# Rescheduling DMA traffic across the attention, Wo, gate/up and down phases: later weight combinations, delayed stores, shared raw-operand pool, earlier prefetch

A Trainium2 kernel in Tile, reviewed for correctness before it was run.

## The reference

~~~python
import numpy as np
import jax
import jax.numpy as jnp
def _softmax(x, axis=-1):
    return jax.nn.softmax(x, axis=axis)
def _gelu(x):
    return jax.nn.gelu(x, approximate=True)
def _silu(x):
    return jax.nn.silu(x)
def _sigmoid(x):
    return jax.nn.sigmoid(x)
def _layernorm(x, axis=-1, eps=1e-05):
    m = jnp.mean(x, axis=axis, keepdims=True)
    v = jnp.var(x, axis=axis, keepdims=True)
    return (x - m) / jnp.sqrt(v + eps)
def _scatter_add(tgt, idx, src, axis=0):
    return tgt.at[idx].add(src)
def _segment_sum(src, seg, n):
    return jax.ops.segment_sum(src, seg, n)
kernel_name = 'mk_seq_postln_d1_jaxref_r4_a90ee1'
def setup_inputs(seed: int=0):
    np.random.seed(seed)
    _w = jnp.asarray
    def _L0_attn_setup():
        import jax, jax.numpy as jnp
        import numpy as np
        B, S, DM = (2, 512, 512)
        H, KVH, HD = (16, 4, 128)
        REP = H // KVH
        ROPE_BASE = 10000.0
        EPS = 1e-06
        def _rope_tables(seq_len, dim):
            inv_freq = 1.0 / ROPE_BASE ** (jnp.arange(0, dim, 2, dtype=jnp.float32) / dim)
            t = jnp.arange(seq_len, dtype=jnp.float32)
            freqs = jnp.outer(t, inv_freq)
            emb = jnp.concatenate([freqs, freqs], -1)
            return (jnp.cos(emb), jnp.sin(emb))
        def _rotate_half(x):
            d = x.shape[-1] // 2
            return jnp.concatenate([-x[..., d:], x[..., :d]], axis=-1)
        key = jax.random.key(seed)
        k0, k1, k2, k3, k4 = jax.random.split(key, 5)
        w = lambda k, o, i: jax.random.normal(k, (o, i), jnp.float32) * (1.0 / np.sqrt(i))
        return {'x': jax.random.normal(k0, (B, S, DM), jnp.float32), 'Wq': w(k1, H * HD, DM), 'Wk': w(k2, KVH * HD, DM), 'Wv': w(k3, KVH * HD, DM), 'Wo': w(k4, DM, H * HD)}
    _L0_attn_in = _L0_attn_setup()
    def _L0_ffn_setup():
        import jax, jax.numpy as jnp
        import numpy as np
        HIDDEN = 512
        INTER = 2048
        SCALE = 64.0
        def fwht(x):
            orig_shape = x.shape
            n = orig_shape[-1]
            x = x.reshape(-1, n)
            h = 1
            while h < n:
                x = x.reshape(-1, n // (2 * h), 2, h)
                a, b = (x[:, :, 0, :], x[:, :, 1, :])
                x = jnp.stack([a + b, a - b], axis=2).reshape(-1, n)
                h *= 2
            return (x / jnp.sqrt(jnp.asarray(n, x.dtype))).reshape(orig_shape)
        key = jax.random.key(seed)
        ks = jax.random.split(key, 8)
        inp = jax.random.normal(ks[0], (4, 512, HIDDEN), dtype=jnp.float32)
        SU_ug = jnp.where(jax.random.bernoulli(ks[1], 0.5, (HIDDEN,)), 1.0, -1.0).astype(jnp.float32)
        SU_dp = jnp.where(jax.random.bernoulli(ks[2], 0.5, (INTER,)), 1.0, -1.0).astype(jnp.float32)
        Wscale_ug = jax.random.uniform(ks[3], (2 * INTER,), jnp.float32, 0.5, 1.5)
        Wscale_dp = jax.random.uniform(ks[4], (HIDDEN,), jnp.float32, 0.5, 1.5)
        W_up = jax.random.normal(ks[5], (INTER, HIDDEN), dtype=jnp.float32) * 0.02
        W_gate = jax.random.normal(ks[6], (INTER, HIDDEN), dtype=jnp.float32) * 0.02
        W_down = jax.random.normal(ks[7], (HIDDEN, INTER), dtype=jnp.float32) * 0.02
        return {'input': inp, 'SU_ug': SU_ug, 'SU_dp': SU_dp, 'Wscale_ug': Wscale_ug, 'Wscale_dp': Wscale_dp, 'W_up': W_up, 'W_gate': W_gate, 'W_down': W_down}
    _L0_ffn_in = _L0_ffn_setup()
    _d = {'L0_attn_x': _L0_attn_in['x'], 'L0_attn_Wq': _L0_attn_in['Wq'], 'L0_attn_Wk': _L0_attn_in['Wk'], 'L0_attn_Wv': _L0_attn_in['Wv'], 'L0_attn_Wo': _L0_attn_in['Wo'], 'L0_ffn_SU_ug': _L0_ffn_in['SU_ug'], 'L0_ffn_SU_dp': _L0_ffn_in['SU_dp'], 'L0_ffn_Wscale_ug': _L0_ffn_in['Wscale_ug'], 'L0_ffn_Wscale_dp': _L0_ffn_in['Wscale_dp'], 'L0_ffn_W_up': _L0_ffn_in['W_up'], 'L0_ffn_W_gate': _L0_ffn_in['W_gate'], 'L0_ffn_W_down': _L0_ffn_in['W_down']}
    _x0 = _d['L0_attn_x']
    _d['L0_attn_x'] = jax.random.normal(jax.random.fold_in(jax.random.key(seed), 1), (1, 4096, 512), dtype=_x0.dtype)
    del _x0
    return _d
def reference(L0_attn_x, L0_attn_Wq, L0_attn_Wk, L0_attn_Wv, L0_attn_Wo, L0_ffn_SU_ug, L0_ffn_SU_dp, L0_ffn_Wscale_ug, L0_ffn_Wscale_dp, L0_ffn_W_up, L0_ffn_W_gate, L0_ffn_W_down):
    def _L0_attn_ref(x, Wq, Wk, Wv, Wo):
        import jax, jax.numpy as jnp
        import numpy as np
        B, S, DM = (2, 512, 512)
        H, KVH, HD = (16, 4, 128)
        REP = H // KVH
        ROPE_BASE = 10000.0
        EPS = 1e-06
        def _rope_tables(seq_len, dim):
            inv_freq = 1.0 / ROPE_BASE ** (jnp.arange(0, dim, 2, dtype=jnp.float32) / dim)
            t = jnp.arange(seq_len, dtype=jnp.float32)
            freqs = jnp.outer(t, inv_freq)
            emb = jnp.concatenate([freqs, freqs], -1)
            return (jnp.cos(emb), jnp.sin(emb))
        def _rotate_half(x):
            d = x.shape[-1] // 2
            return jnp.concatenate([-x[..., d:], x[..., :d]], axis=-1)
        bsz, seq_len, _ = x.shape
        q = (x @ Wq.T).reshape(bsz, seq_len, H, HD).transpose(0, 2, 1, 3)
        k = (x @ Wk.T).reshape(bsz, seq_len, KVH, HD).transpose(0, 2, 1, 3)
        v = (x @ Wv.T).reshape(bsz, seq_len, KVH, HD).transpose(0, 2, 1, 3)
        cos, sin = _rope_tables(seq_len, HD)
        cos, sin = (cos[None, None], sin[None, None])
        q = q * cos + _rotate_half(q) * sin
        k = k * cos + _rotate_half(k) * sin
        k = jnp.repeat(k, REP, axis=1)
        v = jnp.repeat(v, REP, axis=1)
        qf = jax.nn.elu(q) + 1.0
        kf = jax.nn.elu(k) + 1.0
        qf_t = qf.transpose(2, 0, 1, 3)
        kf_t = kf.transpose(2, 0, 1, 3)
        v_t = v.transpose(2, 0, 1, 3)
        def step(carry, inp):
            state, z = carry
            q_s, k_s, v_s = inp
            state = state + k_s[..., :, None] * v_s[..., None, :]
            z = z + k_s
            num = jnp.einsum('bhe,bhed->bhd', q_s, state)
            den = jnp.einsum('bhe,bhe->bh', q_s, z)[..., None] + EPS
            return ((state, z), num / den)
        init = (jnp.zeros((bsz, H, HD, HD), x.dtype), jnp.zeros((bsz, H, HD), x.dtype))
        _, out = jax.lax.scan(step, init, (qf_t, kf_t, v_t))
        out = out.transpose(1, 0, 2, 3).reshape(bsz, seq_len, H * HD)
        return out @ Wo.T
    def _L0_ffn_ref(input, SU_ug, SU_dp, Wscale_ug, Wscale_dp, W_up, W_gate, W_down):
        import jax, jax.numpy as jnp
        import numpy as np
        HIDDEN = 512
        INTER = 2048
        SCALE = 64.0
        def fwht(x):
            orig_shape = x.shape
            n = orig_shape[-1]
            x = x.reshape(-1, n)
            h = 1
            while h < n:
                x = x.reshape(-1, n // (2 * h), 2, h)
                a, b = (x[:, :, 0, :], x[:, :, 1, :])
                x = jnp.stack([a + b, a - b], axis=2).reshape(-1, n)
                h *= 2
            return (x / jnp.sqrt(jnp.asarray(n, x.dtype))).reshape(orig_shape)
        n = SU_ug.shape[0]
        x = input.reshape(-1, n)
        x = fwht(x * SU_ug) / SCALE
        x_up = x @ W_up.T * (Wscale_ug[:INTER] * SCALE)
        x_gate = x @ W_gate.T * (Wscale_ug[INTER:] * SCALE)
        x = jax.nn.silu(x_gate) * x_up
        x = fwht(x * SU_dp) / SCALE
        x = x @ W_down.T * (Wscale_dp * SCALE)
        return x.reshape(input.shape)
    x = L0_attn_x
    x = _layernorm(x + _L0_attn_ref(x, L0_attn_Wq, L0_attn_Wk, L0_attn_Wv, L0_attn_Wo), axis=-1)
    x = _layernorm(x + _L0_ffn_ref(x, L0_ffn_SU_ug, L0_ffn_SU_dp, L0_ffn_Wscale_ug, L0_ffn_Wscale_dp, L0_ffn_W_up, L0_ffn_W_gate, L0_ffn_W_down), axis=-1)
    return x
_drawn_inputs = setup_inputs
def setup_inputs(seed=0):
    import zlib
    import numpy as np
    out = dict(_drawn_inputs(seed))
    spreads = {}
    factors = {}
    for name, (base, spread) in spreads.items():
        noise = np.random.default_rng([zlib.crc32(name.encode()), seed]).standard_normal(out[name].shape)
        drawn = base * np.exp(spread * noise) if base else spread * noise
        out[name] = jnp.asarray(drawn.astype(out[name].dtype))
    for name, factor in factors.items():
        out[name] = (out[name] * factor).astype(out[name].dtype)
    return out
~~~

## The kernel before

This version passed the check below.

Parts that the change does not touch are left out, as marked.

~~~python
from contextlib import ExitStack
import numpy as np
import concourse.bass as bass
import concourse.tile as tile
from concourse import mybir
from concourse._compat import with_exitstack
F32 = mybir.dt.float32
F32R = mybir.dt.float32r
I32 = mybir.dt.int32
AF = mybir.ActivationFunctionType
ALU = mybir.AluOpType
AX = mybir.AxisListType
PSUM = bass.MemoryType.PSUM
DRAM = bass.MemoryType.DRAM
NTOK, DM, NH, KVH, HD, INTER = 4096, 512, 16, 4, 128, 2048
TB = 256
NB = NTOK // TB
EPS_DEN = 1e-6
EPS_LN = 1e-5
QA = 5
SA = 1
TAIL = 4
LAG = 1
def rsqrt_small(nc, pool, v, tag):
    n = v.shape[1]
    y = pool.tile([128, n], F32, tag=tag + "y", name=tag + "y")
    a = pool.tile([128, n], F32, tag=tag + "a", name=tag + "a")
# ... lines 28 to 40 left out
):
    nc = tc.nc
    V, S, G, T = nc.vector, nc.scalar, nc.gpsimd, nc.tensor
# ... lines 44 to 51 left out
    cpool = ctx.enter_context(tc.tile_pool(name="cpool", bufs=1))
    wres = ctx.enter_context(tc.tile_pool(name="wres", bufs=28))
    praw = ctx.enter_context(tc.tile_pool(name="praw", bufs=3))
    pout = ctx.enter_context(tc.tile_pool(name="pout", bufs=3))
    dram = ctx.enter_context(tc.tile_pool(name="dram", bufs=1, space=DRAM))
    num_d = [dram.tile([128, KVH, 512], F32, name=f"num_d{t}") for t in range(32)]
    den_d = [dram.tile([KVH, 4, 2, 64], F32, name=f"den_d{t}") for t in range(32)]
    rec_d = [dram.tile([2048], F32, name=f"rec_d{t}") for t in range(32)]
    y_d = [dram.tile([128, DM], F32, name=f"y_d{t}") for t in range(32)]
    xs_d = [dram.tile([128, 2, 1024], F32, name=f"xs_d{b}") for b in range(NB)]
    yq_d = [[dram.tile([128, 2, 512], F32, name=f"yq_d{f}_{k}") for k in range(7)] for f in range(4)]
    was_d = [{k: dram.tile([128, 512], F32, name=f"was_d{p}{k}") for k in ("S1", "S2", "S3", "S4")} for p in range(8)]
    hop_d = [dram.tile([7, 2, 128, 8, 256], F32, name=f"hop_d{f}") for f in range(4)]
    wdop_d = [dram.tile([128, 8, 256], F32, name=f"wdop_d{k}") for k in range(7)]
    idt = cpool.tile([128, 128], F32, name="idt")
    rowm_s = cpool.tile([128, 1], F32, name="rowm_s")
    selr = cpool.tile([128, 4, 4], F32R, name="selr")
    sel32 = cpool.tile([128, 16], F32, name="sel32")
    def load_raw(src):
        raw = praw.tile([128, 512], F32, tag="raw", name="raw")
        dma(raw, src)
        return raw
    def hilo(hi, lo, src, eng=V):
        S.activation(hi, src, AF.Copy)
        eng.tensor_tensor(lo, src, hi.bitcast(F32), ALU.subtract)
    def load_w(src, pool=wres, eng=V, **kw):
        raw = load_raw(src)
        hi, lo = (pool.tile([128, 512], F32R, tag="w", name=n, **kw) for n in ("wh", "wl"))
        hilo(hi, lo, raw, eng)
        return hi, lo
    WO = []
# ... lines 83 to 87 left out
    def recip(b):
        dn = pout.tile([128, 2, 16], F32, tag="dn", name="dn", bufs=2)
# ... lines 90 to 95 left out
    def pre_rb(t, g, pin=False):
        rb = late["p"].tile([128, 512], F32, tag="rb", name="rb", bufs=5)
        dma(rb, rec_d[t][g * 512:(g + 1) * 512].partition_broadcast(128), pin)
        cur[t]["rb"].append(rb)
    def pre(t):
        if t in (12, 16):
            recip(NB - 2 + (t == 16))
        nt = late["p"].tile([128, 16, 128], F32, tag="nt", name="nt", bufs=2)
# ... lines 104 to 111 left out
        if t % 2 == 0:
            cur["yp"] = late["p"].tile([128, 2, DM], F32, tag="yp", name="yp", bufs=3)
        cur[t]["yp"] = cur["yp"]
        dma(cur["yp"][:, t % 2], x_n[t * 128:(t + 1) * 128])
    with ExitStack() as es:
        early = ExitStack()
        pe = early.enter_context(tc.tile_pool(name="ae", bufs=2, side="right"))
        p1 = es.enter_context(tc.tile_pool(name="a1", bufs=1))
        p2 = es.enter_context(tc.tile_pool(name="a2", bufs=2))
        p3 = es.enter_context(tc.tile_pool(name="a3", bufs=3))
        pmm = es.enter_context(tc.tile_pool(name="pmm", bufs=3, space=PSUM))
        psc = es.enter_context(tc.tile_pool(name="psc", bufs=1, space=PSUM))
        pnum = es.enter_context(tc.tile_pool(name="pnum", bufs=2, space=PSUM))
        pden = es.enter_context(tc.tile_pool(name="pden", bufs=1, space=PSUM))
        pst = es.enter_context(tc.tile_pool(name="pst", bufs=1, space=PSUM))
        ones4 = p1.tile([128, 4], F32, name="ones4")
        G.memset(ones4, 1.0)
        neg1 = p1.tile([128, 1], F32, name="neg1")
        G.memset(neg1, -1.0)
        W = {}
# ... lines 132 to 139 left out
        def load_x(n):
            b = n % NB
            hi = pe.tile([128, 4, 256], F32R, tag="xh", name="xh")
            lo = pe.tile([128, 4, 256], F32R, tag="xl", name="xl")
# ... lines 144 to 154 left out
            csb = pe.tile([128, 2, 256], F32, tag="csb", name="csb")
            dma(csb, cs[b])
            blk[n] = dict(xh=hi, xl=lo, csb=csb)
        def proj_v(n):
            s, b = divmod(n, NB)
            B = blk[n]
            ps = pmm.tile([128, 2, 256], F32, tag="mm", name="ps_v")
# ... lines 162 to 169 left out
            v32 = pe.tile([128, 2, 256], F32, tag="v32", name="v32")
            S.activation(v32, ps, AF.Copy)
            vhl = p1.tile([128, 2, 2, 256], F32R, tag="vhl", name="vhl")
# ... lines 173 to 175 left out
            vd = p2.tile([128, 2, 4, 256], F32R, tag="vd", name="vd")
# ... lines 177 to 180 left out
            vs = p1.tile([128, 2, 256], F32, tag="vs", name="vs")
# ... lines 182 to 188 left out
        def rope(ps, csb, f):
            cosb = csb[:, 0:1].to_broadcast([128, 2, 256])
            sinb = csb[:, 1:2].to_broadcast([128, 2, 256])
            sw = pe.tile([128, 2, 256], F32, tag="sw", name="sw", bufs=3)
# ... lines 193 to 197 left out
            x1 = pe.tile([128, 2, 256], F32, tag="x1", name="x1", bufs=3)
# ... lines 199 to 204 left out
        def proj(n, keys):
            B = blk[n]
            ps = pmm.tile([128, 2, 256], F32, tag="mm", name="ps_qk")
# ... lines 208 to 215 left out
        def proj_k(n):
            s, b = divmod(n, NB)
            B = blk[n]
            ps = proj(n, [("k", s, 0), ("k", s, 1)])
            kft = pe.tile([128, 2, 320], F32, tag="kft", name="kft")
# ... lines 221 to 225 left out
            khl = p2.tile([128, 2, 4, 2, 64], F32R, tag="khl", name="khl")
# ... lines 227 to 231 left out
            z = p2.tile([128, 2, 4], F32, tag="z", name="z")
            dz = p2.tile([128, 2, 4], F32, tag="dz", name="dz")
            for g in range(2):
                V.tensor_reduce(dz[:, g], kft[:, g, 1:257].rearrange("p (c j) -> p c j", c=4),
                                AX.X, ALU.add)
                V.tensor_tensor_scan(z[:, g], ones4, dz[:, g], blk[n - 1]["z"][:, g, 3:4] if b else 0.0,
                                     ALU.mult, ALU.add)
            V.tensor_copy(kh[:, :, :, 0], z)
            V.tensor_tensor(kl[:, :, :, 0], z, kh[:, :, :, 0].bitcast(F32), ALU.subtract)
            B.update(kft=kft, z=z, khl=khl)
        def nat_k(n):
            B = blk[n]
            kft = B["kft"]
            pt = pst.tile([128, 2, 2, 128], F32, tag="st", name="pt")
# ... lines 246 to 248 left out
            kfn = p1.tile([128, 2, 2, 128], F32, tag="kfn", name="kfn")
# ... lines 250 to 252 left out
        def state(n, g):
            s, b = divmod(n, NB)
            B = blk[n]
            ps = pst.tile([128, 4, 128], F32, tag="st", name="ps_s")
# ... lines 257 to 260 left out
            s32 = p3.tile([128, 4, 128], F32, tag="s32", name="s32")
            for i in (0, 2):
                if i:
                    prev = s32[:, 1:2]
                elif b:
                    prev = blk[n - 1]["S"][g][2][:, 3:4]
                else:
                    V.tensor_copy(s32[:, 0:2], ps[:, 0:2])
                    continue
                V.tensor_tensor(s32[:, i:i + 2], ps[:, i:i + 2], prev.to_broadcast([128, 2, 128]), ALU.add)
            sh = p3.tile([128, 4, 128], F32R, tag="sh", name="sh")
            sl = p3.tile([128, 4, 128], F32R, tag="sl", name="sl")
            B["S"].append((sh, sl, s32))
            yield
            S.activation(sh, s32, AF.Copy)
            yield
            V.tensor_tensor(sl, s32, sh.bitcast(F32), ALU.subtract)
        def proj_q(j):
            n, g, hp = j // 4, j // 2 % 2, j % 2
            s, b = divmod(n, NB)
            B = blk[n]
            ps = proj(n, [("q", s, g, 2 * hp), ("q", s, g, 2 * hp + 1)])
            f = yield from rope(ps, B["csb"], None)
            if hp == 0:
                B["q", g] = tuple(p3.tile([128, 4, 256], F32R, tag=t, name=t, bufs=4) for t in ("qh", "ql"))
            qh, ql = (a[:, 2 * hp:2 * hp + 2] for a in B["q", g])
            S.activation(qh, f, AF.Copy)
            yield
            V.tensor_tensor(ql, f, qh.bitcast(F32), ALU.subtract)
        def scores(j):
            n, g, p = slots[j]
            B = blk[n]
            qh, ql = B["q", g]
            pool, tag = (pmm, "mm") if j >= NQ - TAIL and j % 2 else (psc, "sc")
            ps = pool.tile([128, 2, 256], F32, tag=tag, name="ps_sc")
            for c2 in range(2):
# ... lines 297 to 302 left out
            am = p2.tile([64, 512], F32, tag="am", name="am")
            A = p3.tile([128, 2, 256], F32R, tag="A", name="A", bufs=4)
# ... lines 305 to 307 left out
            B["A", g, p] = A
            yield
            V.tensor_tensor(am, psf[0:64], Af[0:64].bitcast(F32), ALU.subtract)
            V.tensor_tensor(Af[64:128], psf[64:128], am, ALU.add)
# ... lines 312 to 315 left out
        def av(n, g, p):
            s, b = divmod(n, NB)
            B = blk[n]
            A = B.pop(("A", g, p))
            qh, ql = B["q", g]
            sh, sl, _ = B["S"][g]
            gs = slice(g * 128, (g + 1) * 128)
            if p == 0:
                B["den", g] = pden.tile([4, 256], F32, tag="den", name="ps_den")
            den = B["den", g]
            ps = pnum.tile([128, 2, 256], F32, tag="num", name="ps_num")
            for c2 in range(2):
                c = 2 * p + c2
                t = slice(64 * c, 64 * c + 64)
                ops = [(sh[:, c], qh[:, :, t]), (sh[:, c], ql[:, :, t]), (sl[:, c], qh[:, :, t]),
                       (B["vd"][:, 0, c, gs], A[:, c2]), (B["vd"][:, 1, c, gs], A[:, c2])]
                for i, (l, r) in enumerate(ops):
                    T.matmul(ps[:, c2], l, r, start=i == 0, stop=i == len(ops) - 1)
                T.matmul(den, selr[:, c], A[:, c2], start=c == 0, stop=c == 3)
            gg = 2 * s + g
            num = p3.tile([128, 4, 2, 64], F32, tag="num", name="num")
# ... lines 337 to 339 left out
            if p == 1:
                ds = pout.tile([4, 256], F32, tag="ds", name="ds", bufs=2)
# ... lines 342 to 345 left out
        def wcomb(p):
            r = {}
            for it in range(2):
                for kh in range(2):
                    x = wres.tile([128, 2, 2, 128], F32, tag="w", name="wq")
                    dma(x, wug[2 * p + it].rearrange("p (u k m) -> p u k m", u=2, k=4)[:, :, 2 * kh:2 * kh + 2])
                    r[it, kh] = x
            for key, o, a, b, op in (("S3", (0, 0), (0, 0), (1, 0), ALU.subtract), ("S1", (1, 0), (1, 0), (1, 1), ALU.add),
                                     ("S2", (1, 1), (0, 0), (1, 1), ALU.subtract), ("S4", (0, 1), (0, 1), (1, 1), ALU.add)):
                G.tensor_tensor(r[o], r[a], r[b], op)
                dma(was_d[p][key], r[o].rearrange("p u k m -> p (u k m)"))
        N = 2 * NB
        slots = [(n, g, p) for n in range(N) for g in range(2) for p in range(2)]
        NQ = len(slots)
# ... lines 360 to 393 left out
        for i, (n, g, p) in enumerate(slots):
            nxt = n + 1 < N
            sl = (g, p)
            r = i - 4 * (NB - 1)
            if r == -6:
# ... lines 399 to 407 left out
            if i == NQ - 3:
                early.close()
                late["s"] = ExitStack()
                late["p"] = late["s"].enter_context(tc.tile_pool(name="cl", bufs=2, side="right", reuse_waits="tile"))
                pre(0)
            go(gq)
            if sl == (0, 1):
                go(gk)
            if sl == (1, 0):
                go(gk)
            gq2 = proj_q(i + QA) if i + QA < NQ else None
            go(gq2)
            if sl == (0, 0):
                gk = proj_k(n + 1) if nxt else None
                go(gk)
                go(gs1)
                gs2 = state(n, 1)
                go(gs2)
            elif sl == (0, 1):
                gv = proj_v(n + 1) if nxt else None
                go(gv)
                go(gk)
                if n + 2 < N:
                    run(load_x(n + 2))
            elif sl == (1, 0):
                if nxt:
                    nat_k(n + 1)
            else:
                gs1 = state(n + 1, 0) if nxt else None
                go(gs1)
            go(gq)
            gsc = []
            while nsc < NQ and nsc <= i + SA + (i >= NQ - TAIL) + (i > NQ - TAIL):
                gsc.append(scores(nsc))
                go(gsc[-1])
                nsc += 1
            go(gq)
            if sl == (0, 0):
                go(gs2)
            elif sl == (0, 1):
                go(gv)
            elif sl == (1, 1):
                go(gs1)
            av(n, g, p)
            if sl == (0, 0):
                go(gs2)
            for x in gsc:
                go(x)
            gq = gq2
            if sl == (1, 0) and 3 <= n < 11:
                wcomb(n - 3)
            if sl == (1, 1):
                if NB + LAG <= n < N - 2 + LAG:
                    recip(n - NB - LAG)
                blk.pop(n - 1, None)
        pre(1)
    mid = ctx.enter_context(tc.tile_pool(name="mid", bufs=1, reuse_waits="tile"))
    sut = mid.tile([128, 4], F32, name="sut")
    wsc = mid.tile([128, 2, 16], F32, name="wsc")
    had32 = mid.tile([128, 128], F32, name="had32")
    hadr = mid.tile([128, 128], F32R, name="hadr")
    sudp = mid.tile([128, 16], F32, name="sudp")
    wsdp = mid.tile([128, DM], F32, name="wsdp")
    yop = ctx.enter_context(tc.tile_pool(name="yop", bufs=16, reuse_waits="tile"))
    def ytile(shape, dt, name):
        return yop.tile(list(shape), dt, tag="yo", name=name)
    def xtile(shape, dt, name):
        return mid.tile(list(shape), dt, tag="x4", name=name, bufs=2)
    def layer_norm(pool, xs, tag):
        n = len(xs)
        bs = pool.tile([128, n, 6], F32, tag="bs", name="bs")
        mv = pool.tile([128, n, 2], F32, tag="mv", name="mv")
        vv = pool.tile([128, n], F32, tag="vv", name="vv")
        nb = pool.tile([128, n], F32, tag="nb", name="nb")
# ... lines 482 to 489 left out
    SEQ = ("a", "c", "a", "b", "a", "a", "b")
    WKEY = ("A11", "A12", "S2", "S1", "S3", "A22", "S4")
    YKEY = ("B11", "B21", "T2", "T1", "T3", "T4", "B22")
    def front(i, y2, spool, ptr, phd, alloc):
        f, c = divmod(i, 4)
        d = alloc[1]([128, 2, 4, 128], F32, "fd")
        for e in range(2):
# ... lines 497 to 499 left out
            for k in range(4):
                S.activation(ps[:, k], ps[:, k], AF.Copy, scale=sut[:, k:k + 1])
            hl = alloc[0]([128, 2, 4, 128], F32R, "fhl")
            hilo(hl[:, 0], hl[:, 1], ps)
            yield
            ps = phd([128, 4, 128], "ps_hd")
            T.matmul(ps, hadr, hl[:, 0], start=True, stop=False)
            T.matmul(ps, hadr, hl[:, 1], start=False, stop=True)
            pa = ps.rearrange("p (a b) m -> p a b m", b=2)
            odd = spool.tile([128, 2, 128], F32, tag="odd", name="odd", bufs=1)
            S.activation(odd, pa[:, :, 1], AF.Copy)
            da = d[:, e].rearrange("p (a b) m -> p a b m", b=2)
            V.tensor_tensor(da[:, :, 0], pa[:, :, 0], odd, ALU.add)
            V.tensor_tensor(da[:, :, 1], pa[:, :, 0], odd, ALU.subtract)
            yield
        q = alloc[0]([128, 2, 2, 2, 128], F32, "fq")
        G.tensor_tensor(q[:, 0], d[:, :, 0:2], d[:, :, 2:4], ALU.add)
        G.tensor_tensor(q[:, 1], d[:, :, 0:2], d[:, :, 2:4], ALU.subtract)
        def put(key, x):
            dma(yq_d[f][YKEY.index(key)][:, :, c * 128:(c + 1) * 128], x)
        put("B11", q[:, 0, 0])
        put("B21", q[:, 1, 0])
        put("B22", q[:, 1, 1])
        put("T3", d[:, 1, 2:4])
        yield
        tt = alloc[1]([128, 3, 2, 128], F32, "ft")
        G.tensor_tensor(tt[:, 0], q[:, 0, 1], q[:, 0, 0], ALU.subtract)
        G.tensor_tensor(tt[:, 1], tt[:, 0], q[:, 1, 1], ALU.subtract)
        G.tensor_tensor(tt[:, 2], tt[:, 1], q[:, 1, 0], ALU.add)
        put("T1", tt[:, 0])
        put("T2", tt[:, 1])
        put("T4", tt[:, 2])
    def yload(f, s):
        raw = (xtile if f else ytile)([128, 2, 512], F32, "yraw")
        dma(raw, yq_d[f][s])
        return raw
    def ysplit(s, raw):
        hi, lo = (ytile([128, 2, 512], F32R, n) for n in ("yoh", "yol"))
        if YKEY[s] == "T3":
            S.activation(hi, raw, AF.Copy, scale=-2.0)
            V.scalar_tensor_tensor(lo, raw, -2.0, hi.bitcast(F32), ALU.mult, ALU.subtract)
        else:
            hilo(hi, lo, raw)
        return hi, lo
    def step(g, n=1):
        for _ in range(n):
            if g is not None:
                next(g, None)
    YOPS = {}
    RAW, AOP = {}, {}
    def aload(n, s, x):
        p, key = n % 8, WKEY[s]
        if key[0] == "A":
            it, kh = 2 * p + (key[1] == "2"), key[2] == "2"
            dma(x, wug[it].rearrange("p (u k m) -> p u k m", u=2, k=4)[:, :, 2 * kh:2 * kh + 2])
        else:
            dma(x, was_d[p][key].rearrange("p (u k m) -> p u k m", u=2, k=2))
        RAW[n, s] = x
    def asplit(n, s):
        hi, lo = (wres.tile([128, 2, 2, 128], F32R, tag="w", name=x) for x in ("woh", "wol"))
        hilo(hi, lo, RAW.pop((n, s)))
        AOP[n, s] = (hi, lo)
    with ExitStack() as es:
        p2 = es.enter_context(tc.tile_pool(name="c2", bufs=2, reuse_waits="tile"))
        pwo = es.enter_context(tc.tile_pool(name="pwo", bufs=3, space=PSUM, reuse_waits="tile"))
        pfd = es.enter_context(tc.tile_pool(name="pfd", bufs=1, space=PSUM, reuse_waits="tile"))
        pon = es.enter_context(tc.tile_pool(name="pon", bufs=2, space=PSUM, reuse_waits="tile"))
        def norm_o(t, g):
            c = cur[t]
            rb = c["rb"][g].rearrange("p (h n) -> p h n", h=4)
            if g % 2 == 0:
                o32 = pon.tile([128, 4, 128], F32, tag="on", name="ps_on")
                V.tensor_tensor(o32, c["nt"][:, 4 * g:4 * g + 4], rb, ALU.mult)
            else:
                o32 = p2.tile([128, 4, 128], F32, tag="o32", name="o32")
                G.tensor_tensor(o32, c["nt"][:, 4 * g:4 * g + 4], rb, ALU.mult)
            hi, lo = (p2.tile([128, 4, 128], F32R, tag="o", name=n, bufs=8) for n in ("oh", "ol"))
            hilo(hi, lo, o32)
            c[g] = (hi, lo)
        load_wo(NH)
        for h in (NH - 2, NH - 1):
            w = xtile([128, 2, 512], F32R, "wx")
            hilo(w[:, 0], w[:, 1], load_raw(wo[h]))
            WO.append((w[:, 0], w[:, 1]))
        for g in range(KVH):
            norm_o(0, g)
# ... lines 586 to 594 left out
        def prep_down(qq):
            res = []
            for q in (qq, qq + 4):
                hl = []
                for j in range(2):
                    raw = praw.tile([128, 8, 64], F32, tag="raw", name="draw")
                    dma(raw, wd[q][:, 8 * j:8 * j + 8])
                    x = ytile([128, 2, 8, 64], F32R, "dhl")
                    hilo(x[:, 0], x[:, 1], raw)
                    hl.append(x)
                    yield
                a = ytile([128, 16, 64], F32, "dba")
                for j in range(2):
                    ps = pfd.tile([128, 8, 64], F32, tag="fd", name="ps_fd")
                    T.matmul(ps, hadr, hl[j][:, 0], start=True, stop=False)
                    T.matmul(ps, hadr, hl[j][:, 1], start=False, stop=True)
                    V.tensor_tensor(a[:, 8 * j:8 * j + 8], ps,
                                    wsdp[:, None, q * 64:(q + 1) * 64].to_broadcast([128, 8, 64]), ALU.mult)
                    yield
                for stp in range(4):
                    w = 1 << stp
                    b = ytile([128, 16, 64], F32, "dbb")
                    aa = a.rearrange("p (n r w) d -> p n r w d", r=2, w=w)
                    bb = b.rearrange("p (n r w) d -> p n r w d", r=2, w=w)
                    for r, op in ((0, ALU.add), (1, ALU.subtract)):
                        G.tensor_tensor(bb[:, :, r], aa[:, :, 0], aa[:, :, 1], op)
                    a = b
                    yield
                res.append(a)
            b11, b21 = (res[0].rearrange("p (i r) d -> p i r d", r=2)[:, :, r] for r in range(2))
            b12, b22 = (res[1].rearrange("p (i r) d -> p i r d", r=2)[:, :, r] for r in range(2))
            tt = [ytile([128, 2, 8, 64], F32, "dt") for _ in range(2)]
            B = {"B11": b11, "B21": b21, "B22": b22, "T3": tt[0][:, 0], "T1": tt[0][:, 1],
                 "T2": tt[1][:, 0], "T4": tt[1][:, 1]}
            fn = {"T3": (b22, b12, ALU.subtract), "T1": (b12, b11, ALU.subtract),
                  "T2": (B["T1"], b22, ALU.subtract), "T4": (B["T2"], b21, ALU.add)}
            for key in ("B11", "B21", "B22", "T3", "T1", "T2", "T4"):
                if key in fn:
                    G.tensor_tensor(B[key], *fn[key])
                dma(wdop_d[YKEY.index(key)][:, :, qq * 64:(qq + 1) * 64], B[key])
                if key in fn:
                    yield
        def prep_all():
            for qq in range(4):
                yield from prep_down(qq)
        def wo_front(i, y2):
            yield from front(i, y2, p2, lambda s, n: pfd.tile(s, F32, tag="tr", name=n),
                             lambda s, n: pfd.tile(s, F32, tag="hd", name=n), (ytile, ytile))
        gd = prep_all()
        fr = []
        raws = []
        for t in range(32):
            if t + 2 < 32:
                pre(t + 2)
            ps = pwo.tile([128, DM], F32, tag="wo", name="ps_wo")
            i = 0
            for g in range(KVH):
# ... lines 652 to 661 left out
                if t + 1 < 32:
                    norm_o(t + 1, g)
                    if t + 2 < 32:
                        pre_rb(t + 2, g)
            yp = cur[t]["yp"]
            y = yp[:, t % 2]
            V.tensor_tensor(y, ps, y, ALU.add)
            cur.pop(t)
            if t % 2:
                layer_norm(p2, [yp[:, 0], yp[:, 1]], "r1")
                for j in range(2):
                    dma(y_d[t - 1 + j], yp[:, j])
                if t < 24:
                    fr.append(wo_front(t // 2, [yp[:, 0], yp[:, 1]]))
            if t >= 1:
                step(gd, 4)
            for x in list(fr):
                step(x, 3)
            fr = fr[-2:]
            if 26 <= t:
                for s in ((t - 26,) if t < 31 else (5, 6)):
                    YOPS[s] = ysplit(s, yload(0, s))
            if t >= 29 and t < 31:
                x = late["p"].tile([128, 16, 128], F32, tag="nt", name="araw0", bufs=2)
                x = x.rearrange("p (s u k) m -> p s u k m", s=4, u=2)
                for s in range(4 * (t - 29), min(7, 4 * (t - 29) + 4)):
                    aload(0, s, x[:, s % 4])
        late["s"].close()
    pgu = ctx.enter_context(tc.tile_pool(name="pgu", bufs=2, space=PSUM, reuse_waits="tile"))
    BW = [None] * 7
    with ExitStack() as es:
        pa = es.enter_context(tc.tile_pool(name="g1", bufs=1, reuse_waits="tile"))
        def utile(name):
            return pa.tile([128, 512], F32, tag="u", name=name, bufs=16)
        def araw(name):
            return pa.tile([128, 2, 2, 128], F32, tag="ar", name=name, bufs=10)
        def ff_front(i):
            y2 = []
            for e in range(2):
                y = utile("y_nat")
                dma(y, y_d[2 * i + e])
                y2.append(y)
            yield
            yield from front(i, y2, pa, lambda s, n: pgu.tile(s, F32, tag="a", name=n, bufs=4),
                             lambda s, n: pgu.tile(s, F32, tag="a", name=n, bufs=4), (ytile, xtile))
        def load_b(s):
            RAW["b", s] = []
            for j in range(4):
                x = pa.tile([128, 2, 256], F32, tag="ar", name="braw", bufs=10)
                dma(x, wdop_d[s][:, 2 * j:2 * j + 2])
                RAW["b", s].append(x)
        def split_b(s):
            raw = RAW.pop(("b", s))
            ops = [[], []]
            for j in range(2):
                hl = [wres.tile([128, 2, 256], F32R, tag="w", name=x) for x in ("wdh", "wdl")]
                hilo(*hl, raw[j])
                for l in range(2):
                    ops[l] += [hl[l][:, 0], hl[l][:, 1]]
            hl = [ytile([128, 4, 256], F32R, x) for x in ("wdzh", "wdzl")]
            for j in range(2):
                hilo(hl[0][:, 2 * j:2 * j + 2], hl[1][:, 2 * j:2 * j + 2], raw[2 + j], G if j else V)
            for l in range(2):
                ops[l] += [hl[l][:, r] for r in range(4)]
            BW[s] = ops
        for s in range(7):
            aload(1, s, araw("A"))
        NS = 32
        yraw = []
        fr = None
        for n in range(NS):
            f, p = divmod(n, 8)
            bank, sv, c = {}, {}, {}
            def emit(u, q, x):
                if u == 1:
                    S.activation(x, x, AF.Silu)
                    c["g", q] = x
                else:
                    G.tensor_tensor(x, x, c.pop(("g", q)), ALU.mult)
                    c["h", q] = x
            if n in (1, 3, 5, 7):
                fr = ff_front(12 + n // 2)
            new = {}
            for s, tag in enumerate(SEQ):
                first = SEQ.index(tag) == s
                wh, wl = AOP.pop((n, s))
                yh, yl = YOPS[s]
                for u in (1, 0):
                    if first:
                        bank[tag, u] = pgu.tile([128, 512], F32, tag=tag, name="ps_" + tag, bufs=4 if tag == "a" else 2)
                    ps = bank[tag, u]
                    i = 0
                    for k in range(2):
                        for w, y in ((wh, yh), (wh, yl), (wl, yh)):
                            T.matmul(ps, w[:, u, k], y[:, k], start=first and i == 0, stop=i == 5,
                                     skip_group_check=not first)
                            i += 1
                    it = 2 * p + (s >= 4 and s < 6)
                    sc = wsc[:, u, it:it + 1]
                    if s in (0, 2, 4):
                        x = pa.tile([128, 512], F32, tag="sv", name="sv", bufs=6)
                        S.activation(x, ps, AF.Copy, scale=sc)
                        sv[s, u] = x
                    if s in (1, 4, 6):
                        src, k, q = {1: (ps, 0, 0), 4: (bank.get(("b", u)), 4, 3), 6: (ps, 2, 1)}[s]
                        x = utile("cc")
                        V.scalar_tensor_tensor(x, src, sc, sv[k, u], ALU.mult, ALU.add)
                        emit(u, q, x)
                    if s == 5:
                        if u == 1:
                            x = utile("sg")
                            S.activation(x, ps, AF.Silu, scale=sc)
                            c["g", 2] = x
                        else:
                            x = c.pop(("g", 2))
                            V.scalar_tensor_tensor(x, ps, sc, x, ALU.mult, ALU.mult)
                            c["h", 2] = x
                if n + 1 < NS:
                    asplit(n + 1, s)
                if n + 2 < NS:
                    aload(n + 2, s, araw("A"))
                if p == 7:
                    if f < 3:
                        if s == 0:
                            yraw = [yload(f + 1, 0)]
                        if s < 6:
                            yraw.append(yload(f + 1, s + 1))
                        new[s] = ysplit(s, yraw[s])
                    else:
                        if s == 0:
                            load_b(0)
                            load_b(1)
                        split_b(s)
                        if s + 2 < 7:
                            load_b(s + 2)
                step(fr)
            YOPS.update(new)
            H = {"A11": c["h", 0], "A12": c["h", 2], "A21": c["h", 1], "A22": c["h", 3]}
            def put(key):
                dma(hop_d[f][WKEY.index(key)].rearrange("j p i t -> p j i t")[:, :, p],
                    H[key].rearrange("p (j t) -> p j t", j=2))
            for key in ("A11", "A12", "A22"):
                put(key)
            for key, x0, x1, op in (("S1", "A21", "A22", ALU.add), ("S3", "A11", "A21", ALU.subtract),
                                    ("S2", "S3", "A22", ALU.subtract), ("S4", "A12", "S2", ALU.add)):
                H[key] = utile("h" + key)
                G.tensor_tensor(H[key], H[x0], H[x1], op)
                put(key)
    with ExitStack() as es:
        pd = es.enter_context(tc.tile_pool(name="d1", bufs=2, reuse_waits="tile"))
        units = [(f, jp) for f in range(4) for jp in range(2)]
        order = [(n, s) for n in range(len(units)) for s in range(7)]
        for n in range(1, len(units)):
            order.remove((n, 0))
            order.insert(order.index((n - 1, 5)), (n, 0))
        HR, HOP, YN, bank = {}, {}, {}, {}
        def h_load(n, s):
            f, jp = units[n]
            HR[n, s] = []
            for qd in range(4):
                raw = pd.tile([128, 2, 256], F32, tag="hr", name="hraw", bufs=8)
                dma(raw, hop_d[f][s, jp, :, 2 * qd:2 * qd + 2])
                HR[n, s].append(raw)
            if s == 0:
                YN[n] = []
                for half in range(2):
                    y = (pd.tile([128, 2, 512], F32, tag="yn", name="yres") if half else
                         xtile([128, 2, 512], F32, "yres"))
                    for j in range(2):
                        dma(y[:, j], y_d[8 * f + 2 * (2 * jp + j) + half])
                    YN[n].append(y)
        def h_split(n, s):
            HOP[n, s] = []
            for qd, raw in enumerate(HR.pop((n, s))):
                hi, lo = (pd.tile([128, 2, 256], F32R, tag="ad", name=x, bufs=20) for x in ("hah", "hal"))
                hilo(hi, lo, raw, G if qd == 1 or (qd == 3 and s % 2) else V)
                HOP[n, s].append((hi, lo))
        def finish(n, half):
            f, jp = units[n]
            y = YN[n][half]
            layer_norm(pd, [y[:, 0], y[:, 1]], "r2")
            for j in range(2):
                t = 8 * f + 2 * (2 * jp + j) + half
                dma(out[t * 128:(t + 1) * 128], y[:, j])
        h_load(*order[0])
        h_load(*order[1])
        h_split(*order[0])
        for idx, (n, s) in enumerate(order):
            if idx + 2 < len(order):
                h_load(*order[idx + 2])
            if idx + 1 < len(order):
                h_split(*order[idx + 1])
            tag = SEQ[s]
            first = SEQ.index(tag) == s
            if first:
                bank[n, tag] = pgu.tile([128, 2, 256], F32, tag=tag, name="ps_d" + tag, bufs=4 if tag == "a" else 2)
            ps = bank[n, tag]
            ops = HOP.pop((n, s))
            i = 0
            for ip in range(8):
                qd, r = divmod(ip, 2)
                for j in range(2):
                    js = slice(j * 128, (j + 1) * 128)
                    for al, bl in ((0, 0), (0, 1), (1, 0)):
                        T.matmul(ps[:, j], ops[qd][al][:, r, js], BW[s][bl][ip], start=first and i == 0, stop=i >= 45,
                                 skip_group_check=True)
                        i += 1
            y0, y1 = YN[n]
            lo, hi = slice(0, 256), slice(256, 512)
            def acc(y, cols, src):
                V.tensor_tensor(y[:, :, cols], src, y[:, :, cols], ALU.add)
            if s in (0, 1):
                acc(y0, lo, ps)
            elif s == 2:
                acc(y0, hi, ps)
            elif s == 4:
                acc(y1, hi, ps)
                acc(y1, hi, bank[n, "b"])
            elif s == 5:
                acc(y1, lo, ps)
                finish(n, 1)
            elif s == 6:
                acc(y0, hi, ps)
                finish(n, 0)
def _layout(inp):
# ... lines 887 to 891 left out
    arr["x_n"] = c(x)
    tk = lambda w, n: c(np.asarray(w).reshape(n, 128, 4, 128).transpose(0, 3, 2, 1)).reshape(n, 128, 512)
    arr["wq"] = tk(inp["L0_attn_Wq"], NH)
    arr["wk"] = tk(inp["L0_attn_Wk"], KVH)
# ... lines 896 to 903 left out
    inv = f(1.0) / np.power(f(10000.0), np.arange(0, HD, 2, dtype=f) / f(HD))
    fr = np.outer(np.arange(NTOK, dtype=f), inv.astype(f)).astype(f)
    co, si = np.cos(fr).T, np.sin(fr).T
    cs = np.stack([np.concatenate([co, co], 0), np.concatenate([-si, si], 0)], axis=1)
    arr["cs"] = c(cs.reshape(128, 2, NB, TB).transpose(2, 0, 1, 3)).astype(f)
# ... lines 909 to 913 left out
    arr["sel"] = c(np.tile(np.eye(4, dtype=f).reshape(1, 16), (128, 1)))
    r = np.ones((128, 1), f)
    r[0] = r[64] = 0
    arr["rowm"] = r
    return arr
_ORDER = ["x_t", "x_n", "wq", "wk", "wv", "wo", "su_ug", "su_dp", "ws_ug", "ws_dp", "wug", "wd",
          "cs", "ident", "had", "sel", "rowm"]
def kernel(**inputs):
# ... lines 922 to 926 left out
    for name in _ORDER:
        a = np.ascontiguousarray(lay[name])
        arrays[f"in_{name}_dram"] = a
        args.append(nc.dram_tensor(f"in_{name}_dram", a.shape, mybir.dt.from_np(a.dtype), kind="ExternalInput").ap())
    args.append(nc.dram_tensor("out_0_dram", (NTOK, DM), F32, kind="ExternalOutput").ap())
    with tile.TileContext(nc, schedule_with_timeline_sim=True) as tc:
        kernel_body(tc, *args)
    r = _run(nc, [arrays], core_ids=[0])
    return r.results[0]["out_0_dram"].reshape(1, NTOK, DM)
~~~

## The change

The change smooths DMA and engine queues at the phase boundaries. Weight combinations move into the second attention pass. Stores of `y_d`, `yq_d` and `hop_d` are issued some steps after the work that produces them, so a queue does not stall on an unfinished result. Raw operands of the gate/up and down phases share one pool, `rp`, which lets the first `h_load` and the `load_b`/`split_b` work straddle the boundary. The FFN fronts for the last token block move earlier, and the `yload` prefetch starts one trip sooner.

~~~diff
--- before.py
+++ after.py
@@ -453,10 +453,10 @@
                 go(gs2)
             for x in gsc:
                 go(x)
             gq = gq2
-            if sl == (1, 0) and 3 <= n < 11:
-                wcomb(n - 3)
+            if sl == (1, 0) and 18 <= n < 26:
+                wcomb(n - 18)
             if sl == (1, 1):
                 if NB + LAG <= n < N - 2 + LAG:
                     recip(n - NB - LAG)
                 blk.pop(n - 1, None)
@@ -516,8 +516,9 @@
         G.tensor_tensor(q[:, 0], d[:, :, 0:2], d[:, :, 2:4], ALU.add)
         G.tensor_tensor(q[:, 1], d[:, :, 0:2], d[:, :, 2:4], ALU.subtract)
         def put(key, x):
             dma(yq_d[f][YKEY.index(key)][:, :, c * 128:(c + 1) * 128], x)
+        yield
         put("B11", q[:, 0, 0])
         put("B21", q[:, 1, 0])
         put("B22", q[:, 1, 1])
         put("T3", d[:, 1, 2:4])
@@ -525,8 +526,9 @@
         tt = alloc[1]([128, 3, 2, 128], F32, "ft")
         G.tensor_tensor(tt[:, 0], q[:, 0, 1], q[:, 0, 0], ALU.subtract)
         G.tensor_tensor(tt[:, 1], tt[:, 0], q[:, 1, 1], ALU.subtract)
         G.tensor_tensor(tt[:, 2], tt[:, 1], q[:, 1, 0], ALU.add)
+        yield
         put("T1", tt[:, 0])
         put("T2", tt[:, 1])
         put("T4", tt[:, 2])
     def yload(f, s):
@@ -668,34 +670,65 @@
             V.tensor_tensor(y, ps, y, ALU.add)
             cur.pop(t)
             if t % 2:
                 layer_norm(p2, [yp[:, 0], yp[:, 1]], "r1")
-                for j in range(2):
-                    dma(y_d[t - 1 + j], yp[:, j])
+                ylast = yp
                 if t < 24:
                     fr.append(wo_front(t // 2, [yp[:, 0], yp[:, 1]]))
+            if t % 2 == 0 and t or t == 31:
+                for j in range(2):
+                    dma(y_d[t - t % 2 - 2 * (t < 31) + j], ylast[:, j])
             if t >= 1:
                 step(gd, 4)
             for x in list(fr):
                 step(x, 3)
-            fr = fr[-2:]
-            if 26 <= t:
-                for s in ((t - 26,) if t < 31 else (5, 6)):
-                    YOPS[s] = ysplit(s, yload(0, s))
+            fr = fr[-3:]
+            if 24 <= t < 31:
+                YOPS[t - 24] = ysplit(t - 24, yload(0, t - 24))
             if t >= 29 and t < 31:
                 x = late["p"].tile([128, 16, 128], F32, tag="nt", name="araw0", bufs=2)
                 x = x.rearrange("p (s u k) m -> p s u k m", s=4, u=2)
                 for s in range(4 * (t - 29), min(7, 4 * (t - 29) + 4)):
                     aload(0, s, x[:, s % 4])
         late["s"].close()
     pgu = ctx.enter_context(tc.tile_pool(name="pgu", bufs=2, space=PSUM, reuse_waits="tile"))
+    rp = ctx.enter_context(tc.tile_pool(name="rp", bufs=10, reuse_waits="tile"))
     BW = [None] * 7
+    HR, HOP, YN, bank = {}, {}, {}, {}
+    units = [(f, jp) for f in range(4) for jp in range(2)]
+    def h_load(n, s):
+        f, jp = units[n]
+        HR[n, s] = []
+        for qd in range(4):
+            raw = rp.tile([128, 2, 256], F32, tag="ar", name="hraw")
+            dma(raw, hop_d[f][s, jp, :, 2 * qd:2 * qd + 2])
+            HR[n, s].append(raw)
+    def load_b(s):
+        RAW["b", s] = []
+        for j in range(4):
+            x = rp.tile([128, 2, 256], F32, tag="ar", name="braw")
+            dma(x, wdop_d[s][:, 2 * j:2 * j + 2])
+            RAW["b", s].append(x)
+    def split_b(s):
+        raw = RAW.pop(("b", s))
+        ops = [[], []]
+        for j in range(2):
+            hl = [wres.tile([128, 2, 256], F32R, tag="w", name=x) for x in ("wdh", "wdl")]
+            hilo(*hl, raw[j])
+            for l in range(2):
+                ops[l] += [hl[l][:, 0], hl[l][:, 1]]
+        hl = [ytile([128, 4, 256], F32R, x) for x in ("wdzh", "wdzl")]
+        for j in range(2):
+            hilo(hl[0][:, 2 * j:2 * j + 2], hl[1][:, 2 * j:2 * j + 2], raw[2 + j], G if j else V)
+        for l in range(2):
+            ops[l] += [hl[l][:, r] for r in range(4)]
+        BW[s] = ops
     with ExitStack() as es:
         pa = es.enter_context(tc.tile_pool(name="g1", bufs=1, reuse_waits="tile"))
         def utile(name):
             return pa.tile([128, 512], F32, tag="u", name=name, bufs=16)
         def araw(name):
-            return pa.tile([128, 2, 2, 128], F32, tag="ar", name=name, bufs=10)
+            return rp.tile([128, 2, 2, 128], F32, tag="ar", name=name)
         def ff_front(i):
             y2 = []
             for e in range(2):
                 y = utile("y_nat")
@@ -703,32 +736,12 @@
                 y2.append(y)
             yield
             yield from front(i, y2, pa, lambda s, n: pgu.tile(s, F32, tag="a", name=n, bufs=4),
                              lambda s, n: pgu.tile(s, F32, tag="a", name=n, bufs=4), (ytile, xtile))
-        def load_b(s):
-            RAW["b", s] = []
-            for j in range(4):
-                x = pa.tile([128, 2, 256], F32, tag="ar", name="braw", bufs=10)
-                dma(x, wdop_d[s][:, 2 * j:2 * j + 2])
-                RAW["b", s].append(x)
-        def split_b(s):
-            raw = RAW.pop(("b", s))
-            ops = [[], []]
-            for j in range(2):
-                hl = [wres.tile([128, 2, 256], F32R, tag="w", name=x) for x in ("wdh", "wdl")]
-                hilo(*hl, raw[j])
-                for l in range(2):
-                    ops[l] += [hl[l][:, 0], hl[l][:, 1]]
-            hl = [ytile([128, 4, 256], F32R, x) for x in ("wdzh", "wdzl")]
-            for j in range(2):
-                hilo(hl[0][:, 2 * j:2 * j + 2], hl[1][:, 2 * j:2 * j + 2], raw[2 + j], G if j else V)
-            for l in range(2):
-                ops[l] += [hl[l][:, r] for r in range(4)]
-            BW[s] = ops
         for s in range(7):
             aload(1, s, araw("A"))
         NS = 32
-        yraw = []
+        yraw, late_puts = [], []
         fr = None
         for n in range(NS):
             f, p = divmod(n, 8)
             bank, sv, c = {}, {}, {}
@@ -738,10 +751,10 @@
                     c["g", q] = x
                 else:
                     G.tensor_tensor(x, x, c.pop(("g", q)), ALU.mult)
                     c["h", q] = x
-            if n in (1, 3, 5, 7):
-                fr = ff_front(12 + n // 2)
+            if n in (1, 2, 4, 5):
+                fr = ff_front(12 + (1, 2, 4, 5).index(n))
             new = {}
             for s, tag in enumerate(SEQ):
                 first = SEQ.index(tag) == s
                 wh, wl = AOP.pop((n, s))
@@ -775,66 +788,65 @@
                         else:
                             x = c.pop(("g", 2))
                             V.scalar_tensor_tensor(x, ps, sc, x, ALU.mult, ALU.mult)
                             c["h", 2] = x
+                if n and s in (1, 2, 3):
+                    for _ in range(3):
+                        if late_puts:
+                            late_puts.pop(0)()
                 if n + 1 < NS:
                     asplit(n + 1, s)
                 if n + 2 < NS:
                     aload(n + 2, s, araw("A"))
                 if p == 7:
                     if f < 3:
-                        if s == 0:
-                            yraw = [yload(f + 1, 0)]
-                        if s < 6:
-                            yraw.append(yload(f + 1, s + 1))
                         new[s] = ysplit(s, yraw[s])
+                        if s < 5:
+                            yraw.append(yload(f + 1, s + 2))
                     else:
                         if s == 0:
                             load_b(0)
                             load_b(1)
-                        split_b(s)
-                        if s + 2 < 7:
-                            load_b(s + 2)
+                        if s in (1, 3, 5):
+                            split_b(s // 2)
+                        if s == 1:
+                            load_b(2)
+                        if s == 5:
+                            h_load(0, 0)
                 step(fr)
+            if p == 6 and f < 3:
+                yraw = [yload(f + 1, 0), yload(f + 1, 1)]
             YOPS.update(new)
             H = {"A11": c["h", 0], "A12": c["h", 2], "A21": c["h", 1], "A22": c["h", 3]}
-            def put(key):
+            def put(key, f=f, p=p, H=H):
                 dma(hop_d[f][WKEY.index(key)].rearrange("j p i t -> p j i t")[:, :, p],
                     H[key].rearrange("p (j t) -> p j t", j=2))
-            for key in ("A11", "A12", "A22"):
-                put(key)
+            late_puts = [lambda k=k, put=put: put(k) for k in ("A11", "A12", "A22", "S1", "S3", "S2", "S4")]
             for key, x0, x1, op in (("S1", "A21", "A22", ALU.add), ("S3", "A11", "A21", ALU.subtract),
                                     ("S2", "S3", "A22", ALU.subtract), ("S4", "A12", "S2", ALU.add)):
                 H[key] = utile("h" + key)
                 G.tensor_tensor(H[key], H[x0], H[x1], op)
-                put(key)
+        for put in late_puts:
+            put()
     with ExitStack() as es:
         pd = es.enter_context(tc.tile_pool(name="d1", bufs=2, reuse_waits="tile"))
-        units = [(f, jp) for f in range(4) for jp in range(2)]
         order = [(n, s) for n in range(len(units)) for s in range(7)]
         for n in range(1, len(units)):
             order.remove((n, 0))
             order.insert(order.index((n - 1, 5)), (n, 0))
-        HR, HOP, YN, bank = {}, {}, {}, {}
-        def h_load(n, s):
+        def y_load(n):
             f, jp = units[n]
-            HR[n, s] = []
-            for qd in range(4):
-                raw = pd.tile([128, 2, 256], F32, tag="hr", name="hraw", bufs=8)
-                dma(raw, hop_d[f][s, jp, :, 2 * qd:2 * qd + 2])
-                HR[n, s].append(raw)
-            if s == 0:
-                YN[n] = []
-                for half in range(2):
-                    y = (pd.tile([128, 2, 512], F32, tag="yn", name="yres") if half else
-                         xtile([128, 2, 512], F32, "yres"))
-                    for j in range(2):
-                        dma(y[:, j], y_d[8 * f + 2 * (2 * jp + j) + half])
-                    YN[n].append(y)
+            YN[n] = []
+            for half in range(2):
+                y = (pd.tile([128, 2, 512], F32, tag="yn", name="yres") if half else
+                     xtile([128, 2, 512], F32, "yres"))
+                for j in range(2):
+                    dma(y[:, j], y_d[8 * f + 2 * (2 * jp + j) + half])
+                YN[n].append(y)
         def h_split(n, s):
             HOP[n, s] = []
             for qd, raw in enumerate(HR.pop((n, s))):
-                hi, lo = (pd.tile([128, 2, 256], F32R, tag="ad", name=x, bufs=20) for x in ("hah", "hal"))
+                hi, lo = (pd.tile([128, 2, 256], F32R, tag="ad", name=x, bufs=19) for x in ("hah", "hal"))
                 hilo(hi, lo, raw, G if qd == 1 or (qd == 3 and s % 2) else V)
                 HOP[n, s].append((hi, lo))
         def finish(n, half):
             f, jp = units[n]
@@ -842,16 +854,23 @@
             layer_norm(pd, [y[:, 0], y[:, 1]], "r2")
             for j in range(2):
                 t = 8 * f + 2 * (2 * jp + j) + half
                 dma(out[t * 128:(t + 1) * 128], y[:, j])
-        h_load(*order[0])
+        h_split(*order[0])
         h_load(*order[1])
-        h_split(*order[0])
+        load_b(3)
+        y_load(0)
         for idx, (n, s) in enumerate(order):
+            if idx + 1 < len(order):
+                h_split(*order[idx + 1])
+            if n == 0 and s + 3 < 7:
+                split_b(s + 3)
             if idx + 2 < len(order):
                 h_load(*order[idx + 2])
-            if idx + 1 < len(order):
-                h_split(*order[idx + 1])
+            if n == 0 and s + 4 < 7:
+                load_b(s + 4)
+            if s == 3 and n + 1 < len(units):
+                y_load(n + 1)
             tag = SEQ[s]
             first = SEQ.index(tag) == s
             if first:
                 bank[n, tag] = pgu.tile([128, 2, 256], F32, tag=tag, name="ps_d" + tag, bufs=4 if tag == "a" else 2)
~~~

## The check

The check is the build for the chip, then a run in the instruction-level simulator with its race detector on. The run must end, and the outputs must be finite and agree with the reference within bounds. The ways it can end:

A. it passes
B. a data race: two accesses to the same memory (SBUF, PSUM or DRAM) that nothing orders, a PSUM bank conflict among them
C. a semaphore race: a wait that different increments can meet, or an increment or clear that is not ordered with a wait and can change what the wait sees
D. deadlock or hang: instructions wait on each other for ever, whether the build finds the cycle, the simulator stops, or the run times out
E. NaN or inf turns up in an output or on the way
F. wrong values: finite, but they differ from the reference by more than the check allows
G. a read of memory that was never written or still holds another tile's data, or an access out of bounds
H. the build refuses the kernel: no space, an operand or instruction that the hardware rules do not allow, or a check of the builder such as low-precision accumulation
I. the chip stops the program with an error

## The review, before the run

**Checked and found sound**

- `y_d` stores: t=2 writes tiles 0 and 1 from the pair normalised at t=1. t=30 writes 28 and 29, and t=31 writes 30 and 31. `yp` has three slots. `pre(t + 2)` at t=4 needs the slot of pair 0, whose store was issued at t=2.
- Wo-phase fronts: `front` now takes 8 `next` calls. `step(x, 3)` gives 9 over three trips, and `fr[-3:]` keeps a front long enough. The last one (t=23) ends at t=25.
- `yo` slots: `prep_all` has 80 yields and is spent by t=20 or 21. YOPS takes 14 of 16 slots, and `yload(0, s)` uses the remainder one at a time.
- `late_puts`: three pops at each of s=1, 2, 3 cover seven stores. `f`, `p`, `H`, `k` and `put` are bound by default arguments. The `u` tag holds about 12 of 16 at its peak.
- `rp`: at n=31, `load_b(0)` and `load_b(1)` hold 8 of 10. Each later load follows a split. In the down phase, `h_load` plus `load_b` again hold 8.
- `wres`: at n=31, 14 A operands plus 12 from three `split_b` calls make 26 of 28. The other splits come after the A operands are dead, and `BW[s]` is always ready before unit (0, s).
- `ad` with 19 slots: two operand sets need 16. The down phase holds about 2 KiB per partition more than before, which appears to fit.
- `y_load(n + 1)` at s=3 precedes (n+1, 0). Its `x4` slot was freed by `finish(n - 1, 0)`.
- `x4` prefetch: two loads at p=6, then one load after each split, seven in all.

**Less certain**

`wcomb` at n=18..25 needs four spare `wres` slots in pass 1. The weight swap starts near slot 54, and `wcomb` starts at slot 74. The `load_wo` calls inside the slot loop are not shown. If they took the spare slots before n=26, `wcomb` would have to wait until others are freed.

**Least trusted: the FFN fronts**

`if n in (1, 2, 4, 5): fr = ff_front(...)` overwrites `fr`. Within a trip, `step(fr)` runs once per `s`, so seven times. The calls that `ff_front` needs are:

1. load `y_nat`
2. e=0, first half
3. e=0, second half
4. e=1, first half
5. e=1, second half
6. compute `q`, then the new `yield`
7. put B11, B21, B22 and T3
8. compute `tt`, then the second new `yield`
9. put T1, T2 and T4

Nine calls are needed. The old `front` needed seven in total, and the old trips (1, 3, 5, 7) gave fourteen.

Front 12 starts at n=1, gets calls 1 to 7, and is replaced at n=2. Front 13 has n=2 and n=3 and finishes. Front 14 starts at n=4 and is replaced at n=5 after seven calls. Front 15 finishes at n=6. Nothing resumes the dropped generators.

So `put("T1")`, `put("T2")` and `put("T4")` are never emitted for f=3 with c=0 and c=2. In `yq_d[3][2]`, `[3]` and `[5]`, columns 0:128 and 256:384 are never written. These are bufs=1 DRAM tiles with unique names and no other writer.

At n=23, `yload(f + 1, s + 2)` reads the whole `[128, 2, 512]` of those tiles. The simulator's memory there is NaN, and `ysplit` makes `YOPS[2]`, `[3]` and `[5]` from those tiles. The matmuls of n=24..31 use these operands, and `hop_d[3]` and the last token block depend on them. Other columns of the same tiles are written, so a whole-tile check in the builder would not object.

The root is a read of unwritten DRAM. Because the simulator fills such memory with NaN, the visible failure should be NaN.

Chances: A 2%, B 2%, C 1%, D 6%, E 49%, F 4%, G 33%, H 3%, I 0%.

Forecast: E

## The result

The version produced NaN or inf.

~~~text
NonfiniteError: yq_d3_2_236 has 65536 nan elements, 50%
~~~

## The repair

A later version passed the same check. Against the failing version:

~~~diff
--- before.py
+++ after.py
@@ -747,18 +747,19 @@
             bank, sv, c = {}, {}, {}
             def emit(u, q, x):
                 if u == 1:
                     S.activation(x, x, AF.Silu)
                     c["g", q] = x
                 else:
                     G.tensor_tensor(x, x, c.pop(("g", q)), ALU.mult)
                     c["h", q] = x
             if n in (1, 2, 4, 5):
+                step(fr, 9)
                 fr = ff_front(12 + (1, 2, 4, 5).index(n))
             new = {}
             for s, tag in enumerate(SEQ):
                 first = SEQ.index(tag) == s
                 wh, wl = AOP.pop((n, s))
                 yh, yl = YOPS[s]
                 for u in (1, 0):
                     if first:
                         bank[tag, u] = pgu.tile([128, 512], F32, tag=tag, name="ps_" + tag, bufs=4 if tag == "a" else 2)
~~~

## Why

The fault is two edits to the FFN fronts of the gate/up phase that, as written, do not work together.

`front` gained two `yield` lines, one before `put("B11", ...)` and one before `put("T1", ...)`. The schedule changed from `if n in (1, 3, 5, 7):` to `if n in (1, 2, 4, 5):`. Each hit executes `fr = ff_front(...)`, which replaces whatever generator `fr` held. `step(fr)` runs once per `s`, so seven times per trip.

A front now needs nine `next` calls from `ff_front`:

- Call 1 loads `y_nat`.
- Calls 2 to 5 do the two halves for each `e`.
- Call 6 computes `q`.
- Call 7 puts B11, B21, B22 and T3.
- Call 8 computes `tt`.
- Call 9 puts T1, T2 and T4.

Before the change the last two pairs were one call each, so seven calls were enough, exactly one trip. By this count the new trip list alone would have let every old `front` finish. The new yields alone would have let every front finish under the old trip list, which gave every front at least fourteen calls. Neither combination was run.

With both edits the trips come out as follows:

- Front 12 gets seven calls at n=1 and is replaced at n=2.
- Front 13 gets n=2 and n=3 and finishes.
- Front 14 gets seven calls at n=4 and is replaced at n=5.
- Front 15 gets n=5 and n=6 and finishes.

Fronts 12 and 14 are f=3 with c=0 and c=2. They stop at the `yield` just before `tt = ...`, so `tt` is neither computed nor stored. `YKEY` places T2, T1 and T4 at indices 2, 3 and 5. Columns 0:128 and 256:384 of `yq_d[3][2]`, `[3]` and `[5]` are never written.

The message reads `yq_d3_2_236 has 65536 nan elements, 50%`. The tile holds 128·2·512 = 131072 elements, and two of four column blocks are 128·2·256 = 65536, which is half. The name and the count both match. In code order `yload(3, 0)` and `yload(3, 1)` come first, at n=22. `yload(3, 2)`, at n=23 with s=0, is the first load of an incomplete tile.

The repair adds `step(fr, 9)` before the replacement. At n=1 `fr` is `None` and `step` does nothing. At n=2 and n=5 it gives fronts 12 and 14 their calls 8 and 9, and the surplus calls are harmless because `next(g, None)` swallows exhaustion. At n=4 front 13 is already finished. All the missing stores are now emitted long before `yload(3, ...)`. This is a cure: it produces the data and hides no check.

The repair touches nothing else. The moved `wcomb`, the delayed `y_d` and `hop_d` stores, the pool `rp`, the 19 slots of `ad` and the earlier `yload` prefetch stay as they were in a version that passed. They have no part in this failure.

The evidence does not settle how far NaN had travelled when the check spoke, nor whether the check fires at the read or later. Lines of `front` are left out, so the call count there rests on the printed yields. The tile index and the 50% agree with it.

## On a chip

It would do harm on a chip: the code never computes or stores those T1, T2 and T4 blocks, so the gate/up matmuls for f=3 would use whatever bytes that DRAM held, most likely with no error raised. This rests on the code. What leftover HBM contains is not shown, so the wrong results could be finite or not.

## The review in hindsight

The review named the cause and the right letter. The deciding step was to count calls against trips: "Nine calls are needed", seven `step(fr)` per trip, and "`if n in (1, 2, 4, 5): fr = ff_front(...)` overwrites `fr`". From that it derived the two dropped fronts, the three tile indices and the two column ranges. The tool's tile `yq_d3_2` and its 50% confirm the prediction for the first of the three tiles; the message does not report the other two.

It also gave a reason for choosing E over G, though it still left G at 33%. The DRAM tiles are partly written, and the simulator fills unwritten memory with NaN.

The shortage it left open, of spare `wres` slots for `wcomb` in pass 1, did no harm: the repaired version keeps that move and passed. It depended on lines left out, so holding it at a low chance was fair.

## What to carry to other kernels

When a Python generator spreads emitted instructions over loop trips, count the `next` calls it needs and the calls it receives before its variable is overwritten or its list truncated. Redo that count whenever a `yield` is added or the start trips move closer together, since each edit can be sound while the pair is not. A dropped generator gives no error when the code is emitted: its remaining stores just never exist, and readers of the DRAM tile get unwritten bytes. A share of NaN such as 50% can be matched against the column blocks to find how many generators stopped.
